# Closed-form split-row index table in the setup block, and a deeper ScalarE lag in the node update pipeline

A Trainium2 kernel in raw Bass, reviewed for correctness before it was run.

## The reference

~~~python
import numpy as np
import jax
import jax.numpy as jnp
def _softmax(x, axis=-1):
    return jax.nn.softmax(x, axis=axis)
def _gelu(x):
    return jax.nn.gelu(x, approximate=True)
def _silu(x):
    return jax.nn.silu(x)
def _sigmoid(x):
    return jax.nn.sigmoid(x)
def _layernorm(x, axis=-1, eps=1e-05):
    m = jnp.mean(x, axis=axis, keepdims=True)
    v = jnp.var(x, axis=axis, keepdims=True)
    return (x - m) / jnp.sqrt(v + eps)
def _scatter_add(tgt, idx, src, axis=0):
    return tgt.at[idx].add(src)
def _segment_sum(src, seg, n):
    return jax.ops.segment_sum(src, seg, n)
kernel_name = 'mk_gnn_resnorm_d2_gnn_r8_b3f411'
def setup_inputs(seed: int=0):
    np.random.seed(seed)
    _w = jnp.asarray
    def _rec_inputs():
        import jax
        import jax.numpy as jnp
        _gk = jax.random.key(seed)
        x = -0.000202 + 1 * jax.random.normal(jax.random.fold_in(_gk, 1), (6250, 128), jnp.float32)
        _s = jax.random.randint(jax.random.fold_in(_gk, 2), (50000,), 0, 6250, jnp.int32)
        _d = jax.random.randint(jax.random.fold_in(_gk, 3), (50000,), 0, 6250, jnp.int32)
        _loop = jnp.arange(6250, dtype=jnp.int32)
        src = jnp.concatenate([_s, _d, _loop])
        dst = jnp.concatenate([_d, _s, _loop])
        _o = jnp.argsort(dst, stable=True)
        src = src[_o]
        dst = dst[_o]
        edge_type_8 = jax.random.randint(jax.random.fold_in(_gk, 12), (106250,), 0, 8, jnp.int32)
        return (x, src, dst, edge_type_8)
    x, src, dst, edge_type_8 = _rec_inputs()
    def _L0_gnn_setup():
        import jax, jax.numpy as jnp
        import numpy as np
        N_NODES = 6250
        N_EDGES = 100000
        IN_C = 128
        OUT_C = 128
        BN_EPS = 1e-05
        def mish(x):
            return x * jnp.tanh(jax.nn.softplus(x))
        key = jax.random.key(seed)
        ks = jax.random.split(key, 7)
        x = jax.random.normal(ks[0], (N_NODES, IN_C), dtype=jnp.float32)
        edge_index = jax.random.randint(ks[1], (2, N_EDGES), 0, N_NODES, dtype=jnp.int64)
        s1 = 1.0 / np.sqrt(2 * IN_C)
        s2 = 1.0 / np.sqrt(OUT_C)
        W1 = jax.random.uniform(ks[2], (2 * IN_C, OUT_C), jnp.float32, -s1, s1)
        b1 = jax.random.uniform(ks[3], (OUT_C,), jnp.float32, -s1, s1)
        W2 = jax.random.uniform(ks[4], (OUT_C, OUT_C), jnp.float32, -s2, s2)
        b2 = jax.random.uniform(ks[5], (OUT_C,), jnp.float32, -s2, s2)
        gamma = jnp.ones((OUT_C,), jnp.float32)
        beta = jnp.zeros((OUT_C,), jnp.float32)
        return {'x': x, 'edge_index': edge_index, 'W1': W1, 'b1': b1, 'W2': W2, 'b2': b2, 'gamma': gamma, 'beta': beta}
    _L0_gnn_all = _L0_gnn_setup()
    _L0_gnn_in = {k: v for k, v in _L0_gnn_all.items() if k in ('W1', 'b1', 'W2', 'b2', 'gamma', 'beta')}
    del _L0_gnn_all
    def _L1_gnn_setup():
        import jax, jax.numpy as jnp
        import numpy as np
        N, E, D, R = (6250, 75000, 128, 8)
        def rgcn_conv(x, src, dst, etype, W, root, bias):
            n = x.shape[0]
            r = W.shape[0]
            xw = jnp.einsum('nd,rdo->rno', x, W)
            seg = etype * n + dst
            counts = jax.ops.segment_sum(jnp.ones(src.shape, dtype=x.dtype), seg, num_segments=r * n)
            norm = 1.0 / jnp.maximum(counts[seg], 1.0)
            msg = xw[etype, src] * norm[:, None]
            agg = jax.ops.segment_sum(msg, dst, num_segments=n)
            return agg + x @ root + bias
        key = jax.random.key(seed)
        ks = jax.random.split(key, 16)
        s = 1.0 / np.sqrt(D)
        inp = {'x': jax.random.normal(ks[0], (N, D), dtype=jnp.float32), 'edge_index': jax.random.randint(ks[1], (2, E), 0, N, dtype=jnp.int32), 'edge_type': jax.random.randint(ks[2], (E,), 0, R, dtype=jnp.int32), 'W1': jax.random.normal(ks[3], (R, D, D), dtype=jnp.float32) * s, 'root1': jax.random.normal(ks[4], (D, D), dtype=jnp.float32) * s, 'b1': jnp.zeros((D,), dtype=jnp.float32), 'W2': jax.random.normal(ks[5], (R, D, D), dtype=jnp.float32) * s, 'root2': jax.random.normal(ks[6], (D, D), dtype=jnp.float32) * s, 'b2': jnp.zeros((D,), dtype=jnp.float32), 'W3': jax.random.normal(ks[7], (R, D, D), dtype=jnp.float32) * s, 'root3': jax.random.normal(ks[8], (D, D), dtype=jnp.float32) * s, 'b3': jnp.zeros((D,), dtype=jnp.float32), 'res_w': jax.random.normal(ks[9], (D, D), dtype=jnp.float32) * s, 'res_b': jnp.zeros((D,), dtype=jnp.float32)}
        return inp
    _L1_gnn_all = _L1_gnn_setup()
    _L1_gnn_in = {k: v for k, v in _L1_gnn_all.items() if k in ('W1', 'root1', 'b1', 'W2', 'root2', 'b2', 'W3', 'root3', 'b3', 'res_w', 'res_b')}
    del _L1_gnn_all
    return {'x': x, 'src': src, 'dst': dst, 'edge_type_8': edge_type_8, 'L0_gnn_W1': _L0_gnn_in['W1'], 'L0_gnn_b1': _L0_gnn_in['b1'], 'L0_gnn_W2': _L0_gnn_in['W2'], 'L0_gnn_b2': _L0_gnn_in['b2'], 'L0_gnn_gamma': _L0_gnn_in['gamma'], 'L0_gnn_beta': _L0_gnn_in['beta'], 'L1_gnn_W1': _L1_gnn_in['W1'], 'L1_gnn_root1': _L1_gnn_in['root1'], 'L1_gnn_b1': _L1_gnn_in['b1'], 'L1_gnn_W2': _L1_gnn_in['W2'], 'L1_gnn_root2': _L1_gnn_in['root2'], 'L1_gnn_b2': _L1_gnn_in['b2'], 'L1_gnn_W3': _L1_gnn_in['W3'], 'L1_gnn_root3': _L1_gnn_in['root3'], 'L1_gnn_b3': _L1_gnn_in['b3'], 'L1_gnn_res_w': _L1_gnn_in['res_w'], 'L1_gnn_res_b': _L1_gnn_in['res_b']}
def reference(x, src, dst, edge_type_8, L0_gnn_W1, L0_gnn_b1, L0_gnn_W2, L0_gnn_b2, L0_gnn_gamma, L0_gnn_beta, L1_gnn_W1, L1_gnn_root1, L1_gnn_b1, L1_gnn_W2, L1_gnn_root2, L1_gnn_b2, L1_gnn_W3, L1_gnn_root3, L1_gnn_b3, L1_gnn_res_w, L1_gnn_res_b):
    import jax
    import jax.numpy as jnp
    def _L0_gnn_ref(x, edge_index, W1, b1, W2, b2, gamma, beta):
        import jax, jax.numpy as jnp
        import numpy as np
        N_NODES = 6250
        N_EDGES = 100000
        IN_C = 128
        OUT_C = 128
        BN_EPS = 1e-05
        def mish(x):
            return x * jnp.tanh(jax.nn.softplus(x))
        src, dst = (edge_index[0], edge_index[1])
        x_i = x[dst]
        x_j = x[src]
        feat = jnp.concatenate([x_i, x_j - x_i], axis=-1)
        h = mish(feat @ W1 + b1)
        m = h @ W2 + b2
        agg = jax.ops.segment_max(m, dst, num_segments=N_NODES)
        agg = jnp.where(jnp.isneginf(agg), 0.0, agg)
        mean = jnp.mean(agg, axis=0)
        var = jnp.mean(jnp.square(agg - mean), axis=0)
        y = (agg - mean) * jax.lax.rsqrt(var + BN_EPS) * gamma + beta
        return y
    def _L1_gnn_ref(x, edge_index, edge_type, W1, root1, b1, W2, root2, b2, W3, root3, b3, res_w, res_b):
        import jax, jax.numpy as jnp
        import numpy as np
        N, E, D, R = (6250, 75000, 128, 8)
        def rgcn_conv(x, src, dst, etype, W, root, bias):
            n = x.shape[0]
            r = W.shape[0]
            xw = jnp.einsum('nd,rdo->rno', x, W)
            seg = etype * n + dst
            counts = jax.ops.segment_sum(jnp.ones(src.shape, dtype=x.dtype), seg, num_segments=r * n)
            norm = 1.0 / jnp.maximum(counts[seg], 1.0)
            msg = xw[etype, src] * norm[:, None]
            agg = jax.ops.segment_sum(msg, dst, num_segments=n)
            return agg + x @ root + bias
        src, dst = (edge_index[0], edge_index[1])
        res = x @ res_w + res_b
        h = jax.nn.relu(rgcn_conv(x, src, dst, edge_type, W1, root1, b1))
        h = res + jax.nn.relu(h)
        h = jax.nn.relu(rgcn_conv(h, src, dst, edge_type, W2, root2, b2))
        h = res + jax.nn.relu(h)
        h = jax.nn.relu(rgcn_conv(h, src, dst, edge_type, W3, root3, b3))
        h = res + jax.nn.relu(h)
        return h
    edge_index = jnp.stack([src, dst])
    x = _layernorm(x + _L0_gnn_ref(x, edge_index, L0_gnn_W1, L0_gnn_b1, L0_gnn_W2, L0_gnn_b2, L0_gnn_gamma, L0_gnn_beta), axis=-1)
    x = _layernorm(x + _L1_gnn_ref(x, edge_index, edge_type_8, L1_gnn_W1, L1_gnn_root1, L1_gnn_b1, L1_gnn_W2, L1_gnn_root2, L1_gnn_b2, L1_gnn_W3, L1_gnn_root3, L1_gnn_b3, L1_gnn_res_w, L1_gnn_res_b), axis=-1)
    return x
_drawn_inputs = setup_inputs
def setup_inputs(seed=0):
    import zlib
    import numpy as np
    out = dict(_drawn_inputs(seed))
    spreads = {'L0_gnn_gamma': (1.0, 0.2),
     'L0_gnn_beta': (0.0, 0.1),
     'L1_gnn_b1': (0.0, 0.1),
     'L1_gnn_b2': (0.0, 0.282),
     'L1_gnn_b3': (0.0, 0.543),
     'L1_gnn_res_b': (0.0, 0.1)}
    factors = {'L0_gnn_b2': 8.0}
    for name, (base, spread) in spreads.items():
        noise = np.random.default_rng([zlib.crc32(name.encode()), seed]).standard_normal(out[name].shape)
        drawn = base * np.exp(spread * noise) if base else spread * noise
        out[name] = jnp.asarray(drawn.astype(out[name].dtype))
    for name, factor in factors.items():
        out[name] = (out[name] * factor).astype(out[name].dtype)
    return out
~~~

## The kernel before

This version passed the check below.

Parts that the change does not touch are left out, as marked.

~~~python
from contextlib import ExitStack, nullcontext
import concourse.bass as bass
from concourse import mybir
ALU = mybir.AluOpType
ACT = mybir.ActivationFunctionType
AX = mybir.AxisListType
F32 = mybir.dt.float32
BF16 = mybir.dt.bfloat16
I32 = mybir.dt.int32
SP, DVE = mybir.EngineType.SP, mybir.EngineType.DVE
P = 128
WINDOW = 16
GROUP = 4
SLOTS = 4
CHUNK = 4 * P
BIG = 2.0 ** 100
SPLIT = 3
EPS = 1e-5
EXP_LIMIT = 30.0
def run_steps(engine, step, count, lag, unroll):
    first = 2 * unroll
    assert lag <= first
    stop = count - count % unroll
    for s in range(first):
        step(s, s % unroll)
    with engine.Fori(first // unroll, stop // unroll) as i:
        for phase in range(unroll):
            step(i * unroll + phase, phase)
    for s in range(stop, count + lag):
        step(s, s % unroll)
def active(s, lag, count):
    return not isinstance(s, int) or 0 <= s - lag < count
def later(s, n):
    return not isinstance(s, int) or s >= n
def build_gnn(nc, x, src, dst, edge_type, w1, b1, w2, b2, gamma, beta, conv_w, conv_root, conv_b, res_w, res_b, out):
    N, D = x.shape
    E = src.shape[0]
    R = conv_w[0].shape[0]
    LAYERS = len(conv_w)
    assert D == P and R * WINDOW == P
    UNIT = P * GROUP * SLOTS
    GROUPS = -(-E // UNIT) * SLOTS
    TILES = GROUPS * GROUP
    BLOCKS = -(-(TILES + GROUP * SLOTS) // P)
    COLS = BLOCKS * P
    CHUNKS = -(-N // CHUNK)
    NP = -(-N // P) * P
    LAST = NP - (CHUNKS - 1) * CHUNK
    assert NP >= N + WINDOW and LAST % P == 0 and CHUNKS % 2 == 1
    PAD_DST = 2 * N
    MAX_STEPS = (N - 1) // WINDOW
    STAT = next(n for n in range(512, 0, -1) if N % n == 0)
    STATS = N // STAT
    WIDE = next(n for n in range(5, 0, -1) if STATS % n == 0)
    SIDE = 16 * (1 + GROUP)
    def width(c):
        return (LAST if c == CHUNKS - 1 else CHUNK) if isinstance(c, int) else CHUNK
    with ExitStack() as ctx:
        sems = []
        def sb(name, shape, dt=F32):
            return ctx.enter_context(nc.sbuf_tensor(name, shape, dt))
        def sem(name):
            s = ctx.enter_context(nc.semaphore(name))
            sems.append(s)
            return s
        def dram(name, shape, dt=F32):
            return nc.dram_tensor(name, shape, dt).ap()
        p_tab = dram("p_tab", [NP * SPLIT, P], BF16)
        q_tab = dram("q_tab", [NP, P])
        h_tab = dram("h_tab", [NP, P])
        x1_tab = dram("x1_tab", [NP, P])
        rel_tab = dram("rel_tab", [COLS, P], BF16)
        reset_tab = dram("reset_tab", [COLS, P], BF16)
        fac_tab = dram("fac_tab", [NP, SPLIT * R], BF16)
        acc = sb("acc", [P, NP])
        res_buf = sb("res_buf", [P, NP])
        x_all = res_buf[:, :].rearrange("p (t d) -> p t d", d=P)
# ... lines 78 to 133 left out
        banks = [ctx.enter_context(nc.psum_tensor(f"bank{i}", [P, 512], F32)) for i in range(8)]
# ... lines 135 to 175 left out
        FULL = E // P
        WHOLE = FULL // P
        TAIL = E - FULL * P
        with nc.Block() as block:
# ... lines 180 to 207 left out
            def _(pool):
                link = linker(pool, gather_go)
                pool.memset(x_all[:, NP // P - 1, :], 0.0).then_inc(spread_ready, 1)
                link(pool.memset(ident[:, :], 0.0))
                link(pool.affine_select(out=ident[:, :], in_=ident[:, :], compare_op=ALU.not_equal, fill=1.0,
                                        base=0, pattern=[[-1, P]], channel_multiplier=1))
                link(pool.iota(iota_p[:, :], pattern=[[0, 1]], base=0, channel_multiplier=1,
                               allow_small_or_imprecise_dtypes=True))
                link(pool.iota(iota_row[:, :], pattern=[[1, P]], base=0, channel_multiplier=0,
                               allow_small_or_imprecise_dtypes=True))
                link(pool.iota(wsteps[:, :], pattern=[[WINDOW, MAX_STEPS]], base=WINDOW, channel_multiplier=0,
                               allow_small_or_imprecise_dtypes=True))
                pool.memset(ones_row[:, :], 1.0)
                pool.memset(ones_bf[:, :], 1.0)
                pool.memset(negbig_row[:, :], -BIG)
                pool.memset(big_mat[:, :], BIG)
                pool.memset(shift[:, :], 0.0)
                pool.memset(cols[:, 4 + LAYERS:5 + LAYERS], 0.0)
                pool.memset(w_all[:, LAYERS * R * P:(LAYERS + 1) * R * P], 0.0)
                pool.memset(root_all[:, LAYERS * P:(LAYERS + 1) * P], 0.0)
                pool.drain().then_inc(idx_ready, 1)
                pool.memset(acc[:, :], -BIG)
                pool.memset(cnt[:, :], 0.0)
            @block.vector
            def _(dve):
                link = linker(dve, chain)
                dve.memset(dst_i, PAD_DST)
                dve.memset(src_i, 0)
                dve.memset(type_i, 0)
                dve.drain().then_inc(filled, 1)
                dve.wait_ge(landed, 16 * 9)
                dve.wait_ge(idx_ready, 1)
                link(nc.vector.tensor_copy(dst_f[:, :, :], dst_i))
                link(nc.vector.tensor_copy(src_f, src_i))
                link(nc.vector.tensor_copy(type_f, type_i))
                link(nc.vector.tensor_tensor(starts[:, :, 1:P], dst_f[:, :, 1:P], dst_f[:, :, 0:P - 1], ALU.not_equal))
                link(nc.vector.memset(starts[:, :, 0:1], 1.0))
                link(nc.vector.tensor_scalar(reset_bf, starts, -BIG, None, ALU.mult))
                nc.vector.tensor_copy(lasts[:, :, 0:P - 1], starts[:, :, 1:P]).then_inc(scan_done, 1)
                link(nc.vector.memset(lasts[:, :, P - 1:P], 1.0))
                link(nc.vector.tensor_reduce(lo[:, :], dst_f[:, :, :], AX.X, ALU.min))
                link(nc.vector.scalar_tensor_tensor(out=tmp_r, in0=dst_f[:, :, :], scalar=float(N), in1=dst_f[:, :, :],
                                                    op0=ALU.is_lt, op1=ALU.mult))
                link(nc.vector.tensor_reduce(hi, tmp_r, AX.X, ALU.max))
                link(nc.vector.tensor_tensor(hi, hi, lo[:, :], ALU.subtract))
                link(nc.vector.tensor_reduce(pair[:, 0:1], hi, AX.X, ALU.max))
                link(nc.vector.tensor_tensor(tmp_r[:, :, 1:P], dst_f[:, :, 1:P], dst_f[:, :, 0:P - 1], ALU.is_lt))
                link(nc.vector.tensor_reduce(pair[:, 1:2], tmp_r[:, :, 1:P], AX.XY, ALU.max))
                nc.vector.tensor_scalar(iota_split[:, :], iota_p[:, :], 0.0, None, ALU.mult).then_inc(hot_ready, 1)
                dve.wait_ge(z_done, 1)
                link(nc.vector.tensor_reduce(top[0:1, 0, 0:2], banks[0][0:1, 0:2 * P].rearrange("a (k q) -> a k q", q=P),
                                             AX.X, ALU.max))
                link(nc.vector.tensor_scalar(hits[0:1, :], wsteps[:, :], top[0:1, 0, 0:1], None, ALU.is_le))
                link(nc.vector.tensor_reduce(top[0:1, 0, 2:3], hits[0:1, :], AX.X, ALU.add))
                link(nc.vector.tensor_scalar(facts_row[:, 0:1], top[0:1, 0, 2:3], 1.0, None, ALU.add))
                link(nc.vector.tensor_scalar(facts_row[:, 1:2], top[0:1, 0, 1:2], P - 1.0, 1.0, ALU.mult, ALU.add))
                link(nc.vector.tensor_copy(facts_row[:, 2:3], top[0:1, 0, 1:2]))
                link(nc.vector.reciprocal(facts_row[:, 3:4], facts_row[:, 1:2]))
                link(nc.vector.tensor_tensor(top[0:1, 0, 4:5], facts_row[:, 0:1], facts_row[:, 1:2], ALU.mult))
                link(nc.vector.tensor_copy(passes_i[:, 0:1], top[0:1, 0, 4:5]))
                nc.vector.tensor_copy(passes_i[:, 1:2], facts_row[:, 0:1]).then_inc(hot_ready, 1)
                dve.wait_ge(z_done, 2)
                nc.vector.tensor_copy(facts[:, :], banks[0][:, 0:4])
                for k in range(1, WINDOW):
                    link(nc.vector.scalar_tensor_tensor(out=iota_split[:, :], in0=iota_p[:, :], scalar=float(SPLIT * k),
                                                        in1=iota_split[:, :], op0=ALU.is_ge, op1=ALU.add))
                dve.wait_ge(landed2[0], 48)
                nc.vector.tensor_tensor(w_pq[:, 0:P], w1a[:, :], w_pq[:, P:2 * P], ALU.subtract)
                nc.vector.tensor_scalar(w2m[:, :], w2m[:, :], -2.0, None, ALU.mult)
                for n, table in enumerate((src_c[:, :], type_c, last_c[:, :])):
                    for half in range(2):
                        dve.wait_ge(m_done, 2 * n + half + 1)
                        a, b = half * GROUP * P, min((half + 1) * GROUP * P, COLS)
                        nc.vector.tensor_copy(table[:, a:b], banks[1 + half + 2 * n][:, 0:b - a])
            @block.scalar
            def _(act):
                whole = N // P
                for a, b in ((0, whole // 2), (whole // 2, whole)):
                    act.dma_start(x_all[:, a:b, :], x[a * P:b * P, :].rearrange("(t p) d -> p t d", p=P)
                                  ).then_inc(landed3[1], 16)
                act.wait_ge(spread_ready, 1)
                act.dma_start(x_all[0:N - whole * P, whole, :], x[whole * P:N, :]).then_inc(landed3[1], 16)
                act.wait_ge(landed3[1], 48)
            @block.tensor
            def _(pe):
                pe.wait_ge(hot_ready, 1)
                for k in range(2):
                    last = nc.tensor.transpose(banks[0][0:1, k * P:(k + 1) * P], pair[:, k:k + 1], ident[:, :])
                last.then_inc(z_done, 1)
                pe.wait_ge(hot_ready, 2)
                nc.tensor.matmul(banks[0][:, 0:4], ones_row[0:1, :], facts_row[:, :], start=True, stop=True).then_inc(z_done, 1)
                for n, table in enumerate((src_f, type_f, lasts)):
                    for a in range(BLOCKS):
                        last = nc.tensor.transpose(banks[1 + 2 * n + a // GROUP][:, (a % GROUP) * P:(a % GROUP + 1) * P],
                                                   table[:, a, :], ident[:, :])
                        if a in (GROUP - 1, BLOCKS - 1):
                            last.then_inc(m_done, 1)
        block_end()
        take = carve()
        rel = take([BLOCKS, P])
        rel_bf = take([BLOCKS, P], BF16)
        rel_c, lastw, inside, work = (take([COLS]) for _ in range(4))
        picks = take([4])
        def window_tables(sweeps=None, by_edge=False):
            def guard(engine):
                return engine.If(sweeps > 1) if sweeps is not None else nullcontext()
            with nc.Block() as block:
                @block.sync
                def _(sp):
                    with guard(sp):
                        sp.wait_ge(scan_done, 1)
# ... lines 319 to 323 left out
                def _(dve):
                    with guard(dve):
                        link = linker(dve, chain)
                        if sweeps is not None:
                            step = 1.0 if by_edge else facts[:, 1:2]
                            link(nc.vector.tensor_scalar(shift[:, 2:3], shift[:, 2:3], step, None, ALU.add))
                            link(nc.vector.tensor_tensor(shift[:, 3:4], shift[:, 2:3], facts[:, 1:2], ALU.is_ge))
                            link(nc.vector.tensor_tensor(shift[:, 1:2], shift[:, 1:2], shift[:, 3:4], ALU.add))
                            link(nc.vector.tensor_tensor(shift[:, 3:4], shift[:, 3:4], facts[:, 1:2], ALU.mult))
                            link(nc.vector.tensor_tensor(shift[:, 2:3], shift[:, 2:3], shift[:, 3:4], ALU.subtract))
# ... lines 334 to 338 left out
                        nc.vector.tensor_tensor(rel, dst_f[:, :, :], base_f[:, :, None].to_broadcast([P, BLOCKS, P]),
                                                ALU.subtract).then_inc(hot_ready, 1)
                        dve.wait_ge(hot_ready, 1)
                        nc.vector.tensor_scalar(rel_bf, rel, -1.0, float(WINDOW), ALU.max, ALU.min).then_inc(scan_done, 1)
                        link(nc.vector.tensor_scalar(picks[:, 0:1], facts[:, 2:3], -1.0, 1.0, ALU.mult, ALU.add))
                        link(nc.vector.tensor_tensor(picks[:, 1:2], iota_p[:, :], shift[:, 2:3], ALU.is_equal))
# ... lines 345 to 364 left out
                def _(pe):
                    with guard(pe):
                        pe.wait_ge(hot_ready, 1)
                        for a in range(BLOCKS):
                            nc.tensor.transpose(banks[a // GROUP][:, (a % GROUP) * P:(a % GROUP + 1) * P], rel[:, a, :],
# ... lines 370 to 383 left out
        with nc.Block() as block:
            @block.sync
            def _(sp):
                def step(c, k):
                    n = width(c) // P
                    sp.wait_ge(z_copied, c + 1)
                    sp.dma_start(q_tab[bass.ds(c * CHUNK, n * P), :].rearrange("(t p) d -> p t d", p=P),
                                 q_rows[:, k, 0:n, :]).then_inc(stored2[k], 16)
# ... lines 392 to 399 left out
            def _(pe):
                def step(c, k):
# ... lines 402 to 409 left out
                    if active(c, 1, CHUNKS):
# ... lines 411 to 413 left out
                        if later(d, 2):
                            pe.wait_ge(chain, d * 5 - 9)
                            pe.wait_ge(z_copied, d - 1)
                        for t in range(n):
                            for half in range(2):
# ... lines 419 to 424 left out
            def _(act):
                def step(s, k):
# ... lines 427 to 434 left out
                    if active(s, 1, CHUNKS):
# ... lines 436 to 438 left out
                        if later(c, 2):
                            act.wait_ge(z_done, c - 1)
                        nc.scalar.copy(xt[:, j, 0:w], banks[j][:, 0:w]).then_inc(turned_copied, 1)
                    if active(s, 2, CHUNKS):
                        c = s - 2
# ... lines 444 to 447 left out
                        nc.scalar.copy(q_rows[:, k, 0:n, :], banks[4 + k][:, 0:n * P].rearrange("p (t d) -> p t d", d=P)
                                       ).then_inc(z_copied, 1)
                        act.wait_ge(chain, c * 5 + 5)
                        nc.scalar.copy(p_parts[:, k, 0:n, 2, :], p_f[:, k, 0:n, :]).then_inc(m_done, 1)
                run_steps(act, step, CHUNKS, 2, 2)
            @block.vector
            def _(dve):
                def step(c, k):
# ... lines 456 to 461 left out
                    nc.vector.tensor_tensor(left, banks[2 + k][:, 0:n * P].rearrange("p (t d) -> p t d", d=P),
                                            b1_rows[:, None, :].to_broadcast([P, n, P]), ALU.add).then_inc(chain, 1)
                    dve.wait_ge(chain, c * 5 + 1)
                    nc.vector.tensor_copy(parts[:, :, 0, :], left).then_inc(chain, 1)
# ... lines 466 to 512 left out
        def edge_sweep():
            with nc.Block() as block:
# ... lines 515 to 518 left out
                def _(sp):
                    def step(s, k):
                        if active(s, 0, GROUPS):
                            if later(s, SLOTS):
                                sp.wait_ge(z_done, s - SLOTS + 1)
                            sp.dma_start(rel_ring[:, k, :], rel_flat[None, bass.ds(s * (GROUP * P), GROUP * P)]
                                         .to_broadcast([WINDOW * SPLIT, GROUP * P])).then_inc(side_landed[k], 16)
                            for t, b in enumerate(tile_bases(SP, s)):
                                sp.dma_start(p_ring[:, k * GROUP + t, :], p_tab[bass.ds(b * SPLIT, WINDOW * SPLIT), :]
# ... lines 528 to 539 left out
                def _(pe):
                    def step(s, k):
# ... lines 542 to 571 left out
                        if active(s, 1, GROUPS):
                            j, slot = s - 1, (k + 3) % SLOTS
                            side_here(pe, j, slot)
                            pe.wait_ge(hot_ready, j + 1)
                            if later(j, SLOTS):
                                pe.wait_ge(g_ready, j - 3)
# ... lines 578 to 593 left out
                def _(act):
# ... lines 595 to 597 left out
                    def step(s, k):
# ... lines 599 to 622 left out
                        if active(s, 5, GROUPS):
                            j = s - 5
                            act.wait_ge(select_ready, j + 1)
                            nc.scalar.copy(select_f[:, c, :, :], select[:, c, :, 0, :]).then_inc(spread_ready, 1)
                    run_steps(act, step, GROUPS, 5, SLOTS)
                @block.vector
                def _(dve):
                    def step(s, k):
# ... lines 631 to 646 left out
                        if active(s, 4, GROUPS):
# ... lines 648 to 652 left out
                            nc.vector.tensor_tensor_scan(scanned[:, b, :], reset_ring[:, k, :], banks[4][:, :],
                                                         0.0, ALU.add, ALU.max).then_inc(scan_done, 1)
                        if active(s, 0, GROUPS):
                            side_here(dve, s, k)
                            if later(s, 2):
                                dve.wait_ge(z_done, s - 1)
                            nc.vector.tensor_scalar(hot[:, b, :], rel_ring[:, k, :], iota_split[0:WINDOW * SPLIT, :], None,
                                                    ALU.is_equal).then_inc(hot_ready, 1)
                        if active(s, 5, GROUPS):
                            j = s - 5
# ... lines 663 to 669 left out
                        if active(s, 7, GROUPS):
# ... lines 671 to 673 left out
                            for t, w in enumerate(tile_bases(DVE, j)):
# ... lines 675 to 678 left out
                                nc.vector.tensor_tensor(cnt[:, bass.ds(w, WINDOW)], cnt[:, bass.ds(w, WINDOW)],
                                                        banks[6 + c][0:R, (GROUP + t) * WINDOW:(GROUP + t + 1) * WINDOW],
                                                        ALU.add).then_inc(merged, 1)
                    run_steps(dve, step, GROUPS, 7, SLOTS)
            block_end()
# ... lines 684 to 694 left out
        with nc.Block() as block:
# ... lines 696 to 708 left out
            def _(dve):
# ... lines 710 to 720 left out
                def part(s, k):
# ... lines 722 to 725 left out
                    nc.vector.scalar_tensor_tensor(out=here, in0=here, scalar=cols[:, 0:1], in1=ok, op0=ALU.add,
                                                   op1=ALU.mult).then_inc(scaled, 1)
                    dve.wait_ge(scaled, s * 2 + 2)
                    for g in range(WIDE):
# ... lines 730 to 737 left out
                link(nc.vector.bn_aggr(mv[:, 0:2], stats))
                nc.vector.tensor_scalar(mv[:, 2:3], mv[:, 1:2], EPS, None, ALU.add).then_inc(hot_ready, 1)
                dve.wait_ge(z_copied, 1)
                link(nc.vector.reciprocal(mv[:, 4:5], mv[:, 3:4]))
                link(nc.vector.tensor_tensor(norm[:, 0:1], mv[:, 4:5], cols[:, 1:2], ALU.mult))
# ... lines 743 to 745 left out
            def _(act):
                act.wait_ge(hot_ready, 1)
                nc.scalar.activation(mv[:, 3:4], mv[:, 2:3], ACT.Sqrt).then_inc(z_copied, 1)
                link = linker(act, act_chain)
                link(nc.scalar.copy(w_cur[:, :], w_all[:, 0:R * P]))
# ... lines 751 to 763 left out
        def ln_stats_of(dve, c, k, n):
# ... lines 765 to 772 left out
            dve.wait_ge(chain, c * 2 + 2)
            nc.vector.tensor_scalar(ln_sd[:, k, 0:n], ln_mv[:, k, 0:n, 1], EPS, None, ALU.add).then_inc(hot_ready, 1)
        def ln_apply(dve, c, k, n):
            nc.vector.reciprocal(ln_sd[:, k, 0:n], ln_sd[:, k, 0:n]).then_inc(g_ready, 1)
# ... lines 777 to 783 left out
        with nc.Block() as block:
# ... lines 785 to 799 left out
            def _(act):
                def step(s, k):
                    j = (k + 1) % 2
                    if active(s, 3, CHUNKS):
# ... lines 804 to 806 left out
                        if later(c, 2):
                            act.wait_ge(window_done, c - 1)
                        nc.scalar.copy(x1_t[:, j, 0:w], banks[2 + j][:, 0:w]).then_inc(turned_copied, 1)
                    if active(s, 0, CHUNKS):
                        w = width(s)
# ... lines 812 to 815 left out
                    if active(s, 4, CHUNKS):
# ... lines 817 to 820 left out
                        stand(act)
                        nc.scalar.copy(acc[:, bass.ds(c * CHUNK, w)], banks[4 + k][:, 0:w]).then_inc(z_copied, 1)
                        nc.scalar.activation(res_buf[:, bass.ds(c * CHUNK, w)], banks[6 + k][:, 0:w], ACT.Identity,
                                             bias=cols[:, 3:4]).then_inc(z_copied, 1)
                    if active(s, 1, CHUNKS):
                        act.wait_ge(hot_ready, s)
                        ln_root(act, j, width(s - 1) // P)
                run_steps(act, step, CHUNKS, 4, 2)
            @block.tensor
            def _(pe):
                def step(s, k):
                    j = (k + 1) % 2
                    if active(s, 3, CHUNKS):
# ... lines 834 to 836 left out
                        if later(c, 2):
                            pe.wait_ge(z_copied, 2 * c - 2)
                        nc.tensor.matmul(banks[4 + j][:, 0:w], root_all[:, 0:P], x1_t[:, j, 0:w], start=True, stop=True)
                        nc.tensor.matmul(banks[6 + j][:, 0:w], resw_sb[:, :], x1_t[:, j, 0:w], start=True, stop=True
# ... lines 841 to 858 left out
            def _(dve):
                def step(s, k):
# ... lines 861 to 869 left out
                    if active(s, 1, CHUNKS):
# ... lines 871 to 875 left out
                        nc.vector.tensor_tensor(v_rows[:, j, 0:n, :], banks[j][:, 0:n * P].rearrange("p (t d) -> p t d", d=P),
                                                res_buf[:, bass.ds(c * CHUNK, n * P)].rearrange("p (t d) -> p t d", d=P),
                                                ALU.add).then_inc(filled, 1)
                        dve.wait_ge(filled, c + 1)
                        ln_stats_of(dve, c, j, n)
# ... lines 881 to 892 left out
        def conv_sweep():
            with nc.Block() as block:
# ... lines 895 to 912 left out
                def _(pe):
                    def step(s, k):
                        b, c = k % 2, (k + 1) % 2
                        if active(s, 3, GROUPS):
                            j, slot = s - 3, (k + 1) % SLOTS
                            pe.wait_ge(select_ready, j + 1)
                            if later(j, 2):
                                pe.wait_ge(z_copied, j - 1)
                            for t in range(GROUP):
                                rows_here(pe, j, slot, t)
# ... lines 923 to 925 left out
                        if active(s, 1, GROUPS):
                            j, slot = s - 1, (k + 3) % SLOTS
                            side_here(pe, j, slot)
                            pe.wait_ge(hot_ready, j + 1)
                            if later(j, 2):
                                pe.wait_ge(scaled, j - 1)
# ... lines 932 to 936 left out
                        if k % 2 == 0 and active(s, 5, GROUPS):
                            j, q = s - 5, 1 - k // 2
                            pe.wait_ge(z_copied, j + 1)
                            if later(j, 4):
                                pe.wait_ge(merged, (j - 3) * GROUP)
# ... lines 942 to 948 left out
                def _(act):
                    for k in range(SLOTS):
                        stage_indices(act, k, k)
                    def step(s, k):
                        if active(s, 3, GROUPS):
# ... lines 954 to 959 left out
                            nc.scalar.copy(z_sb[:, q, half * GROUP:(half + 1) * GROUP, :, :],
                                           banks[half][:, :].rearrange("p (t r n) -> p t r n", r=R, n=WINDOW)
                                           ).then_inc(z_copied, 1)
                    run_steps(act, step, GROUPS, 3, SLOTS)
                @block.vector
                def _(dve):
                    def step(s, k):
                        b, c = k % 2, (k + 1) % 2
                        if active(s, 2, GROUPS):
# ... lines 969 to 977 left out
                            nc.vector.tensor_tensor(fac_sel[:, b, :, :].rearrange("p t (c r) -> p t c r", r=R),
                                                    banks[6 + b][:, 0:GROUP * SPLIT * R].rearrange("p (t c r) -> p t c r", c=SPLIT, r=R),
                                                    type_sel[:, b, :, :, :].to_broadcast([P, GROUP, SPLIT, R]),
                                                    ALU.mult).then_inc(scaled, 1)
                            dve.wait_ge(scaled, j + 1)
                            nc.vector.tensor_reduce(edge_fac[:, b, :], fac_sel[:, b, :, :], AX.X, ALU.add).then_inc(chain, 1)
                            dve.wait_ge(chain, j * 2 + 2)
                            for t in range(GROUP):
                                last = nc.vector.tensor_scalar(onehot[:, b, t, :], iota_row[:, :],
                                                               key_now[:, b, t:t + 1], edge_fac[:, b, t:t + 1],
                                                               ALU.is_equal, ALU.mult)
                            last.then_inc(select_ready, 1)
                        if active(s, 0, GROUPS):
                            side_here(dve, s, k)
                            if later(s, 2):
                                dve.wait_ge(m_done, s - 1)
                            nc.vector.tensor_scalar(hot16[:, b, :], rel_ring16[:, k, :], iota_p[0:WINDOW, :], None,
                                                    ALU.is_equal).then_inc(hot_ready, 1)
                        if active(s, 7, GROUPS):
                            j, slot = s - 7, (k + 1) % SLOTS
                            q, half = slot // 2, slot % 2
                            dve.wait_ge(window_done, j + 1 if half else j + 2)
                            for t, w in enumerate(tile_bases(DVE, j)):
                                if later(j, 1) or t:
                                    dve.wait_ge(merged, j * GROUP + t)
                                col = (half * GROUP + t) * WINDOW
                                nc.vector.tensor_tensor(acc[:, bass.ds(w, WINDOW)], acc[:, bass.ds(w, WINDOW)],
                                                        banks[4 + q][:, col:col + WINDOW], ALU.add).then_inc(merged, 1)
                    run_steps(dve, step, GROUPS, 7, SLOTS)
            block_end()
        take = carve()
        relu_t = take([2, CHUNK])
        h_t = take([2, CHUNK])
        h_rows = take([2, GROUP, P])
        def node_update(layer):
            with nc.Block() as block:
                @block.scalar
                def _(act):
                    nc.scalar.copy(root_cur[:, :], root_all[:, bass.ds((layer + 1) * P, P)]).then_inc(act_chain, 1)
                    def step(c, k):
                        if active(c, 0, CHUNKS):
                            w = width(c)
                            if later(c, 2):
                                act.wait_ge(g_ready, c - 1)
                            nc.scalar.activation(relu_t[:, k, 0:w], acc[:, bass.ds(c * CHUNK, w)], ACT.Relu,
                                                 bias=b_cur[:, :]).then_inc(clamp_ready, 1)
                        if active(c, 1, CHUNKS):
                            d, j = c - 1, (k + 1) % 2
                            w = width(d)
                            act.wait_ge(z_done, d + 1)
                            act.wait_ge(clamp_ready, d + 1)
                            stand(act)
                            nc.scalar.copy(acc[:, bass.ds(d * CHUNK, w)], banks[2 + j][:, 0:w]).then_inc(z_copied, 1)
                    run_steps(act, step, CHUNKS, 1, 2)
                    act.wait_ge(clamp_ready, CHUNKS)
                    nc.scalar.copy(w_cur[:, :], w_all[:, bass.ds((layer + 1) * (R * P), R * P)])
                    nc.scalar.copy(b_cur[:, :], cols[:, bass.ds(layer + 5, 1)])
                @block.vector
                def _(dve):
                    def step(c, k):
                        if active(c, 0, CHUNKS):
                            w = width(c)
                            dve.wait_ge(clamp_ready, c + 1)
                            if later(c, 2):
                                dve.wait_ge(z_done, c - 1)
                            nc.vector.tensor_tensor(h_t[:, k, 0:w], relu_t[:, k, 0:w], res_buf[:, bass.ds(c * CHUNK, w)],
                                                    ALU.add).then_inc(g_ready, 1)
                        if active(c, 1, CHUNKS):
                            d, j = c - 1, (k + 1) % 2
                            n = width(d) // P
                            dve.wait_ge(turned, d + 1)
                            if later(d, 2):
                                dve.wait_ge(stored[j], half16(d, j))
                            nc.vector.tensor_copy(h_rows[:, j, 0:n, :], banks[j][:, 0:n * P].rearrange("p (t d) -> p t d", d=P)
                                                  ).then_inc(turned_copied, 1)
                    run_steps(dve, step, CHUNKS, 1, 2)
                @block.tensor
                def _(pe):
                    pe.wait_ge(act_chain, 1)
                    def step(c, k):
                        w = width(c)
                        pe.wait_ge(g_ready, c + 1)
                        if later(c, 2):
                            pe.wait_ge(turned_copied, c - 1)
                        for t in range(w // P):
                            last = nc.tensor.transpose(banks[k][:, t * P:(t + 1) * P], h_t[:, k, t * P:(t + 1) * P], ident[:, :])
                        last.then_inc(turned, 1)
                        if later(c, 2):
                            pe.wait_ge(z_copied, c - 1)
                        nc.tensor.matmul(banks[2 + k][:, 0:w], root_cur[:, :], h_t[:, k, 0:w], start=True, stop=True
                                         ).then_inc(z_done, 1)
                    run_steps(pe, step, CHUNKS, 0, 2)
                @block.sync
                def _(sp):
                    def step(c, k):
                        n = width(c) // P
                        sp.wait_ge(turned_copied, c + 1)
                        sp.dma_start(h_tab[bass.ds(c * CHUNK, n * P), :].rearrange("(t p) d -> p t d", p=P),
                                     h_rows[:, k, 0:n, :]).then_inc(stored[k], 16)
                    run_steps(sp, step, CHUNKS, 0, 2)
                    for k in range(2):
                        sp.wait_ge(stored[k], 16 * ((CHUNKS + 1 - k) // 2))
# ... lines 1080 to 1087 left out
        with nc.Block() as block:
            @block.sync
            def _(sp):
                def step(c, k):
# ... lines 1092 to 1098 left out
                    if active(c, 2, CHUNKS):
                        d = c - 2
                        sp.wait_ge(scaled, d + 1)
                        if isinstance(d, int) and d == CHUNKS - 1:
                            sp.dma_start(out[d * CHUNK:N, :], x1_rows[0:N - d * CHUNK, k, 0, :]).then_inc(stored[k], 16)
                        else:
                            sp.dma_start(out[bass.ds(d * CHUNK, CHUNK), :].rearrange("(t p) d -> p t d", p=P),
# ... lines 1106 to 1110 left out
            def _(act):
                def step(s, k):
# ... lines 1113 to 1122 left out
                    if active(s, 0, CHUNKS):
                        act.wait_ge(hot_ready, s + 1)
                        ln_root(act, k, width(s) // P)
                run_steps(act, step, CHUNKS, 1, 2)
            @block.vector
            def _(dve):
                def step(s, k):
                    j = (k + 1) % 2
                    if active(s, 1, CHUNKS):
# ... lines 1132 to 1136 left out
                        nc.vector.scalar_tensor_tensor(out=ln_shift[:, j, 0:n], in0=ln_mv[:, j, 0:n, 0], scalar=-1.0,
                                                       in1=ln_sd[:, j, 0:n], op0=ALU.mult, op1=ALU.mult).then_inc(g_ready, 1)
                    if active(s, 0, CHUNKS):
                        n = width(s) // P
# ... lines 1141 to 1144 left out
                        nc.vector.tensor_tensor(v_rows[:, k, 0:n, :], y_rows[:, k, 0:n, :], x_rows[:, k, 0:n, :],
                                                ALU.add).then_inc(filled, 1)
                        dve.wait_ge(filled, s + 1)
                        ln_stats_of(dve, s, k, n)
                run_steps(dve, step, CHUNKS, 1, 2)
_INS = ["x", "src", "dst", "edge_type_8",
# ... lines 1151 to 1153 left out
def kernel(**inputs):
# ... lines 1155 to 1160 left out
    for name in _INS:
        a = _np.ascontiguousarray(inputs[name])
        arrays[f"in_{name}_dram"] = a
        t[name] = nc.dram_tensor(f"in_{name}_dram", a.shape, _mybir.dt.from_np(a.dtype), kind="ExternalInput").ap()
    shape = tuple(inputs["x"].shape)
    out = nc.dram_tensor("out_0_dram", shape, _mybir.dt.float32, kind="ExternalOutput").ap()
# ... lines 1167 to 1174 left out
~~~

## The change

The setup block builds `iota_split`, the table that maps each of the 48 split rows of a window to its node number. It now does so with three VectorE instructions, scaling the partition index and rounding to an integer by adding and subtracting a large constant, in place of a zeroing instruction and fifteen compare-and-add steps. The `hot_ready` signal that rode on the zeroing instruction moves to a drain. In `node_update`, ScalarE evacuates the root matmul two chunks behind its relu instead of one, so that it waits less for TensorE.

~~~diff
--- before.py
+++ after.py
@@ -14,8 +14,9 @@
 SLOTS = 4
 CHUNK = 4 * P
 BIG = 2.0 ** 100
 SPLIT = 3
+ROUND = 2.0 ** 23
 EPS = 1e-5
 EXP_LIMIT = 30.0
 def run_steps(engine, step, count, lag, unroll):
     first = 2 * unroll
@@ -252,9 +253,9 @@
                 link(nc.vector.tensor_tensor(hi, hi, lo[:, :], ALU.subtract))
                 link(nc.vector.tensor_reduce(pair[:, 0:1], hi, AX.X, ALU.max))
                 link(nc.vector.tensor_tensor(tmp_r[:, :, 1:P], dst_f[:, :, 1:P], dst_f[:, :, 0:P - 1], ALU.is_lt))
                 link(nc.vector.tensor_reduce(pair[:, 1:2], tmp_r[:, :, 1:P], AX.XY, ALU.max))
-                nc.vector.tensor_scalar(iota_split[:, :], iota_p[:, :], 0.0, None, ALU.mult).then_inc(hot_ready, 1)
+                dve.drain().then_inc(hot_ready, 1)
                 dve.wait_ge(z_done, 1)
                 link(nc.vector.tensor_reduce(top[0:1, 0, 0:2], banks[0][0:1, 0:2 * P].rearrange("a (k q) -> a k q", q=P),
                                              AX.X, ALU.max))
                 link(nc.vector.tensor_scalar(hits[0:1, :], wsteps[:, :], top[0:1, 0, 0:1], None, ALU.is_le))
@@ -267,11 +268,11 @@
                 link(nc.vector.tensor_copy(passes_i[:, 0:1], top[0:1, 0, 4:5]))
                 nc.vector.tensor_copy(passes_i[:, 1:2], facts_row[:, 0:1]).then_inc(hot_ready, 1)
                 dve.wait_ge(z_done, 2)
                 nc.vector.tensor_copy(facts[:, :], banks[0][:, 0:4])
-                for k in range(1, WINDOW):
-                    link(nc.vector.scalar_tensor_tensor(out=iota_split[:, :], in0=iota_p[:, :], scalar=float(SPLIT * k),
-                                                        in1=iota_split[:, :], op0=ALU.is_ge, op1=ALU.add))
+                link(nc.vector.tensor_scalar(iota_split[:, :], iota_p[:, :], -(SPLIT - 1) / 2, 1.0 / SPLIT, ALU.add, ALU.mult))
+                link(nc.vector.tensor_scalar(iota_split[:, :], iota_split[:, :], ROUND, None, ALU.add))
+                link(nc.vector.tensor_scalar(iota_split[:, :], iota_split[:, :], -ROUND, None, ALU.add))
                 dve.wait_ge(landed2[0], 48)
                 nc.vector.tensor_tensor(w_pq[:, 0:P], w1a[:, :], w_pq[:, P:2 * P], ALU.subtract)
                 nc.vector.tensor_scalar(w2m[:, :], w2m[:, :], -2.0, None, ALU.mult)
                 for n, table in enumerate((src_c[:, :], type_c, last_c[:, :])):
@@ -1020,16 +1021,16 @@
                             if later(c, 2):
                                 act.wait_ge(g_ready, c - 1)
                             nc.scalar.activation(relu_t[:, k, 0:w], acc[:, bass.ds(c * CHUNK, w)], ACT.Relu,
                                                  bias=b_cur[:, :]).then_inc(clamp_ready, 1)
-                        if active(c, 1, CHUNKS):
-                            d, j = c - 1, (k + 1) % 2
+                        if active(c, 2, CHUNKS):
+                            d = c - 2
                             w = width(d)
                             act.wait_ge(z_done, d + 1)
                             act.wait_ge(clamp_ready, d + 1)
                             stand(act)
-                            nc.scalar.copy(acc[:, bass.ds(d * CHUNK, w)], banks[2 + j][:, 0:w]).then_inc(z_copied, 1)
-                    run_steps(act, step, CHUNKS, 1, 2)
+                            nc.scalar.copy(acc[:, bass.ds(d * CHUNK, w)], banks[2 + k][:, 0:w]).then_inc(z_copied, 1)
+                    run_steps(act, step, CHUNKS, 2, 2)
                     act.wait_ge(clamp_ready, CHUNKS)
                     nc.scalar.copy(w_cur[:, :], w_all[:, bass.ds((layer + 1) * (R * P), R * P)])
                     nc.scalar.copy(b_cur[:, :], cols[:, bass.ds(layer + 5, 1)])
                 @block.vector
~~~

## The check

The check is the build for the chip, then a run in the instruction-level simulator with its race detector on. The run must end, and the outputs must be finite and agree with the reference within bounds. The ways it can end:

A. it passes
B. a data race: two accesses to the same memory (SBUF, PSUM or DRAM) that nothing orders, a PSUM bank conflict among them
C. a semaphore race: a wait that different increments can meet, or an increment or clear that is not ordered with a wait and can change what the wait sees
D. deadlock or hang: instructions wait on each other for ever, whether the build finds the cycle, the simulator stops, or the run times out
E. NaN or inf turns up in an output or on the way
F. wrong values: finite, but they differ from the reference by more than the check allows
G. a read of memory that was never written or still holds another tile's data, or an access out of bounds
H. the build refuses the kernel: no space, an operand or instruction that the hardware rules do not allow, or a check of the builder such as low-precision accumulation
I. the chip stops the program with an error

## The review, before the run

**Setup signalling.** `dve.drain().then_inc(hot_ready, 1)` replaces the increment on the removed zeroing instruction. The writes of `pair` before it go through `link`, and a drain waits until the engine is idle, so the PE transposes of `pair` stay ordered. `hot_ready` still reaches 1 and then 2. `iota_p` and `ident` are covered by `idx_ready`. The three new instructions are each linked, so the in-place read-after-write on `iota_split` is ordered. The first one writes the whole table, so nothing unwritten is read.

**Node update, order on ACT.** The order is now relu(0), relu(1), relu(2), copy(0), relu(3), copy(1), and so on.
- relu(c) waits `g_ready` >= c-1, which is h(c-2), the last reader of that `relu_t` half.
- h(c) needs relu(c) and `z_done` >= c-1.
- The matmul of chunk c needs h(c) and `z_copied` >= c-1, which is copy(c-2). ACT issues that copy right after relu(c).
- copy(d) needs the matmul of chunk d, which needs copy(d-2), issued earlier on ACT.

No cycle exists.

**Node update, banks.** d = c-2 has the parity of c, so `banks[2 + k]` is the bank that PE wrote for chunk d. PE cannot overwrite it for chunk d+2 before `z_copied` reaches d+1. PE's transposes use banks 0 and 1, which DVE reads, so they do not collide with the copy.

**Node update, trips.** With N = 6250, CHUNKS = 13. `run_steps` gives static steps 0–3, loop steps 4–11, then 12, 13 and 14. Copies run for d = 0..12. The short last chunk is d = 12 at step 14 with k = 0, and its width is resolved as an integer. `z_copied` and `clamp_ready` both end at 13.

**Node update, `acc` and `b_cur`.** copy(d) still waits `clamp_ready` >= d+1, so relu(d) has read its `acc` chunk. `b_cur` is rewritten only after `clamp_ready` reaches 13.

**Numerics of `iota_split`: the place that deserves the least trust.** The table must hold floor(p/3) for p = 0..47. The code forms (p - 1)/3 and rounds with `ROUND = 2.0 ** 23`. VectorE computes in fp32 (the Trainium skill, "VectorE: DVE Perf Modes"), and the sum is stored as fp32.
- p = 1: 0 → 0. p = 2: 0.333 → 0. p = 3: 0.667 → 1. p = 47: 15.333 → 15. These sums lie at or above 2^23, where fp32 spacing is 1.
- p = 0: the value is -0.333 and the sum is 8388607.667. It lies below 2^23, where fp32 spacing is 0.5. The neighbours are 8388607.5 and 8388608, and the nearer is 8388607.5. Subtracting `ROUND` leaves **-0.5**, not 0.

The old loop gave exactly 0 there. A constant of 1.5 * 2^23 would keep both signs in the spacing-1 range.

**Consequence.** `hot` is `rel_ring` compared by `ALU.is_equal` with `iota_split[0:WINDOW * SPLIT, :]`. `rel` is an integer clamped to [-1, 16], so partition 0 never matches. `p_ring` loads rows `b * SPLIT` onward, so partition 0 should be the leading bf16 part of the window's first node. The selection matmul then adds only the two small remainder parts for every edge with rel = 0.

The window base appears to start from `lo`, the tile's smallest destination, so nearly every tile has such edges. There are about 831 tiles of 128 edges over 6250 nodes, so roughly 13% of nodes have some edges with almost no P term. P has a spread near 0.6 against about 0.4 for Q, so their mish inputs are badly wrong. The error enters the segment max and batch-norm statistics, then spreads through three graph convolutions. All values stay finite, and nothing hangs or races first.

Chances: A 3%, B 2%, C 1%, D 1%, E 1%, F 90%, G 1%, H 1%, I 0%.

Forecast: F

## The result

The version gave wrong values.

~~~text
output 0 (6250, 128): relative error 1.730e-01 (under 2e-2 is asked for); farthest at (733, 31): -0.4288164973258972 for 1.188198447227478
~~~

## The repair

A later version passed the same check. Against the failing version:

~~~diff
--- before.py
+++ after.py
@@ -9,19 +9,19 @@
 I32 = mybir.dt.int32
 SP, DVE = mybir.EngineType.SP, mybir.EngineType.DVE
 P = 128
 WINDOW = 16
 GROUP = 4
 SLOTS = 4
 CHUNK = 4 * P
 BIG = 2.0 ** 100
 SPLIT = 3
-ROUND = 2.0 ** 23
+ROUND = 1.5 * 2.0 ** 23
 EPS = 1e-5
 EXP_LIMIT = 30.0
 def run_steps(engine, step, count, lag, unroll):
     first = 2 * unroll
     assert lag <= first
     stop = count - count % unroll
     for s in range(first):
         step(s, s % unroll)
     with engine.Fori(first // unroll, stop // unroll) as i:
@@ -277,18 +277,19 @@
                 nc.vector.tensor_scalar(w2m[:, :], w2m[:, :], -2.0, None, ALU.mult)
                 for n, table in enumerate((src_c[:, :], type_c, last_c[:, :])):
                     for half in range(2):
                         dve.wait_ge(m_done, 2 * n + half + 1)
                         a, b = half * GROUP * P, min((half + 1) * GROUP * P, COLS)
                         nc.vector.tensor_copy(table[:, a:b], banks[1 + half + 2 * n][:, 0:b - a])
             @block.scalar
             def _(act):
                 whole = N // P
+                act.wait_ge(landed, 16 * 9)
                 for a, b in ((0, whole // 2), (whole // 2, whole)):
                     act.dma_start(x_all[:, a:b, :], x[a * P:b * P, :].rearrange("(t p) d -> p t d", p=P)
                                   ).then_inc(landed3[1], 16)
                 act.wait_ge(spread_ready, 1)
                 act.dma_start(x_all[0:N - whole * P, whole, :], x[whole * P:N, :]).then_inc(landed3[1], 16)
                 act.wait_ge(landed3[1], 48)
             @block.tensor
             def _(pe):
                 pe.wait_ge(hot_ready, 1)
~~~

## Which parts matter

Each of these was run through the same check:

- only the part of the repair at lines 18 to 18 (from `ROUND = 2.0 ** 23`) of the failing version: passed the check
- only the part of the repair at lines 286 to 286 (from `for a, b in ((0, whole // 2), (whole // 2, whole)):`) of the failing version: gave wrong values, as before

## Why

The fault is the rounding constant `ROUND = 2.0 ** 23`, as the new `iota_split` code uses it.

`iota_split` should hold floor(p/3) for the 48 rows of a window, because each node has `SPLIT` = 3 rows. The new code forms (p - 1)/3 with `-(SPLIT - 1) / 2, 1.0 / SPLIT, ALU.add, ALU.mult`. It then adds `ROUND` and takes it away again, so that fp32 rounding leaves an integer.

That holds only where the sum lies in the range where fp32 values are 1 apart, which is from 2^23 to 2^24. For p = 1 to 47 the scaled value runs from 0 to 15.333, so the sum is in that range. The results are 0, 0, 1, 1, 1, and so on up to 15, as wanted.

For p = 0 the scaled value is -0.333, and the sum is 8388607.667, just below 2^23. There fp32 values are 0.5 apart. The neighbours are 8388607.5 and 8388608, and the first is nearer. Taking 2^23 away leaves -0.5. The removed code started from `iota_p` times 0.0 and added compares that are all false at p = 0, so it gave 0.

The table is then the scalar of an equality test: `rel_ring[:, k, :], iota_split[0:WINDOW * SPLIT, :], None, ALU.is_equal`. `rel_bf` comes from a difference of node numbers, clamped to between -1.0 and `float(WINDOW)`. It holds integers, so none equals -0.5, and row 0 of `hot` is zero in every group.

Row 0 of a window's 48 rows of `p_tab` belongs to its first node. `nc.vector.tensor_copy(parts[:, :, 0, :], left)` makes part 0 the bf16 copy of P, so the other two parts carry only remainders. Every edge with rel = 0 therefore loses nearly all of its P term, while its Q term stays.

Those edges feed a segment max and batch-norm statistics, and then three graph convolutions. No value overflows and the wrong table alters no wait, so the run ends with finite numbers: `relative error 1.730e-01 (under 2e-2 is asked for)`.

The repair sets `ROUND = 1.5 * 2.0 ** 23`. Around 12582912 the spacing is 1 on both sides, so -0.333 rounds to 0 and the other rows are unchanged. This line alone passed the check, and it is a cure: the table now holds the intended integers. The pass also shows that, in the simulator, the additions round to nearest and that the table keeps fp32 between them, since truncation would give 0 instead of 1 at p = 3.

The added `act.wait_ge(landed, 16 * 9)` has nothing to do with the fault; alone it gave wrong values as before. The drain that carries `hot_ready` and the deeper ScalarE lag in `node_update` stand unchanged in the version that passes.

The evidence does not settle how many edges have rel = 0, because the lines that form `base_f` are left out. Nor does it show whether node 733 was hit directly or only through its neighbours or the statistics.

## On a chip

The fault should do the same harm on a chip: it is plain fp32 arithmetic feeding an exact comparison, and no checker rule is involved. Rounding to nearest and truncation both give -0.5 at p = 0. This rests on the code and on the Trainium skill's "VectorE: DVE Perf Modes", which says that VectorE computes in fp32 internally; it does not state the rounding mode, on which the repaired rounding also depends. No chip run is shown.

## The review in hindsight

The forecast and the cause were both right. The deciding step was to work the rounding row by row and to include p = 0, the only row whose scaled value is negative: "It lies below 2^23, where fp32 spacing is 0.5." Rows 1 to 47 alone would have made the trick look sound.

The second step was to follow the -0.5 to its use. An exact `ALU.is_equal` against integers turns half a unit of error into a row that never matches, and that row is the leading bf16 part. The review also named 1.5 * 2^23 as the constant that would work, and the run of that line alone confirmed it.

The figure of roughly 13% of nodes rested on the guess that a window's base starts from `lo`, and was worded as such. No run tests it. The tracing of the `node_update` lag found it safe, which agrees with the repaired version keeping that part as it is.

## What to carry to other kernels

When code rounds by adding and subtracting a large constant, evaluate it at the smallest and the largest input, and look hardest at any negative one. With 2^23 a small negative input drops the exact sum into the range where fp32 values are 0.5 apart; 1.5 * 2^23 keeps small values of both signs in the range where they are 1 apart.

When a computed table feeds an equality compare, check every entry for exact equality with the value it replaces. Against integers, a single entry off by half makes its row match nothing, and the outputs can stay finite.
